# A change to a kernel

A Trainium2 kernel in raw Bass. Each change is traced through the code before it is run; then its result is given, and at the end why.

## The inputs

From the reference program:

~~~python
kernel_name = 'mk_adaln_d1_jaxref_r4_0fc955'
~~~

The reference program's inputs, by name, type and shape:

~~~text
L0_attn_x: float32 [2, 2048, 256]
L0_attn_ln_w: float32 [256]
L0_attn_ln_b: float32 [256]
L0_attn_f_W_in: float32 [1024, 256]
L0_attn_f_W_conv: float32 [512, 4]
L0_attn_f_b_conv: float32 [512]
L0_attn_f_W_x: float32 [48, 512]
L0_attn_f_W_dt: float32 [512, 16]
L0_attn_f_b_dt: float32 [512]
L0_attn_f_A_log: float32 [512, 16]
L0_attn_f_D: float32 [512]
L0_attn_f_W_out: float32 [256, 512]
L0_attn_b_W_in: float32 [1024, 256]
L0_attn_b_W_conv: float32 [512, 4]
L0_attn_b_b_conv: float32 [512]
L0_attn_b_W_x: float32 [48, 512]
L0_attn_b_W_dt: float32 [512, 16]
L0_attn_b_b_dt: float32 [512]
L0_attn_b_A_log: float32 [512, 16]
L0_attn_b_D: float32 [512]
L0_attn_b_W_out: float32 [256, 512]
L0_ffn_gate_w: float32 [8, 256]
L0_ffn_w1: float32 [8, 256, 256]
L0_ffn_b1: float32 [8, 256]
L0_ffn_w2: float32 [8, 256, 256]
L0_ffn_b2: float32 [8, 256]
L0_ffn_w3: float32 [8, 256, 256]
L0_ffn_b3: float32 [8, 256]
L0_ffn_sw1: float32 [512, 256]
L0_ffn_sw2: float32 [512, 256]
L0_ffn_sw3: float32 [256, 512]
L0_c: float32 [2, 256]
L0_wmod: float32 [256, 1536]
~~~

## The kernel

This version passes the check below. Parts that the changes do not touch are left out, as marked.

~~~python
from contextlib import ExitStack
import concourse.bass as bass
from concourse import mybir
ALU = mybir.AluOpType
ACT = mybir.ActivationFunctionType
AX_X = mybir.AxisListType.X
F32 = mybir.dt.float32
U32 = mybir.dt.uint32
I32 = mybir.dt.int32
P = 128
BATCH, SEQ, DM = 2, 2048, 256
DI = 2 * DM
# ... lines 13 to 16 left out
TB = 512
NBLK = BATCH * SEQ // TB
SEG = SEQ // TB
NT = TB // P
KD = DM // P
NC = DI // P
GN = 4
NG = DS // GN
CH = P // GN
UNITS = NC * GN
STEPS = 2 * NBLK
ALL_UNITS = STEPS * UNITS
RING = 6
DBU = 3
NE = 8
EPS = 1e-5
ROWS = 2 * DS
PAIRS = 2 * BATCH * SEQ
TILES = PAIRS // P + NE
T3 = NBLK * NT
UNROLL = 4
FILLS = 9
# ... lines 39 to 60 stand in the diff
    return U + 1 - pool_mults(U)
def pool_mults(U):
    return (U + 1) // GN
def mixer_and_experts(nc, A, out):
    with ExitStack() as top:
        sem = lambda name: top.enter_context(nc.semaphore(name))
        dram = lambda name, shape: nc.dram_tensor(name, shape, F32, kind="Internal").ap()
        xnT_dram = dram("xnT_scratch", (NBLK, P, KD * TB))
# ... lines 69 to 74 stand in the diff
        mod_dram = dram("mod_scratch", (P, BATCH * 4 * DM))
        psum = top.enter_context(nc.psum_tensor("psum", [P, 8, TB], F32))
        keep = lambda name, shape, dt=F32: top.enter_context(nc.sbuf_tensor(name, shape, dt))
        ident = keep("ident", [P, P])
        mix = ExitStack()
        sb2 = lambda name, shape, dt=F32: mix.enter_context(nc.sbuf_tensor(name, shape, dt))
        w_in = sb2("w_in", [P, 2, KD, 2 * DI])
        w_x = sb2("w_x", [P, 2, NC, 48])
        w_dt = sb2("w_dt", [48, DI])
        w_out = sb2("w_out", [P, 2, NC, DM])
        neg_a = sb2("neg_a", [P, 2, UNITS, NG])
        b_conv = sb2("b_conv", [P, 2, NC])
        b_dt = sb2("b_dt", [P, 2, NC])
# ... lines 88 to 108 left out
        xnT_out = sb1("xnT_out", [P, 2, KD, TB])
# ... lines 110 to 114 left out
        xnT = sb2("xnT", [P, 2, KD, TB])
        xc = sb2("xc", [P, 2, NC, TB])
        dt = sb2("dt", [P, NC, TB])
        dtu = sb2("dtu", [P, NC, TB])
        sp_tmp = sb2("sp_tmp", [P, NC, TB])
        t_blk = sp_tmp[:, 0:2, :].rearrange("p a b -> p (a b)")
        x_dbl = sp_tmp[0:48, NC - 1, :]
        xp = sb2("xp", [P, 2, TB + HALO])
        halo = sb2("halo", [P, 2, NC, HALO])
        taps = sb2("taps", [P, 2, TAPS, P])
        sz = sb2("sz", [P, NC, TB])
        b_rep = sb2("b_rep", [P, 2, NG, TB])
        c_rep = sb2("c_rep", [P, 2, NG, TB])
        dt_rep = sb2("dt_rep", [P, 2, GN, TB])
        dtu_rep = sb2("dtu_rep", [P, 1, TB])
        dbu = sb2("dbu", [P, DBU, NG, TB])
        hst = sb2("hst", [P, RING, NG, TB])
        state = sb2("state", [P, 2, UNITS, NG, 1])
        mix.close()
        PS_A, PS_U, PS_Y, PS_P = 0, 4, 5, 6
# ... lines 135 to 156 left out
        h2T_r = sb3("h2T_r", [P, KD, TB])
        h2T_s = sb3("h2T_s", [P, KD, TB])
        g_silu = sb3("g_silu", [P, 2, TB])
# ... lines 160 to 166 left out
        before = sb3("before", [P, P])
# ... lines 168 to 227 left out
        xnT_loaded = [sem("xnT_loaded0"), sem("xnT_loaded1")]
        taps_loaded = [sem("taps_loaded0"), sem("taps_loaded1")]
        bank_full = [sem("bank_full0"), sem("bank_full1")]
        bank_free = [sem("bank_free0"), sem("bank_free1")]
        xp_ready = sem("xp_ready")
        bc_stored = sem("bc_stored")
        b_loaded = sem("b_loaded")
        c_loaded = sem("c_loaded")
        dt_stored = sem("dt_stored")
        dt_loaded = [sem("dt_loaded0"), sem("dt_loaded1")]
        sp_relu = sem("sp_relu")
        sp_exp = sem("sp_exp")
        sp_done = sem("sp_done")
# ... lines 241 to 247 stand in the diff
        scan_done = sem("scan_done")
        prod_done = sem("prod_done")
        state_saved = sem("state_saved")
        chunk_summed = sem("chunk_summed")
        yg_done = sem("yg_done")
        t_loaded = sem("t_loaded")
        t_stored = sem("t_stored")
        zeroed = sem("zeroed")
        fills = sem("fills")
        zeros_set = sem("zeros_set")
        f_gate_loaded = sem("f_gate_loaded")
        f_sw_loaded = sem("f_sw_loaded")
        f_w_loaded = sem("f_w_loaded")
# ... lines 261 to 313 left out
        def wait_apart(eng):
            eng.sem_inc(waited, 1)
        def take_bank(pe, kind, q, index):
            n = BANK_USE[kind, q, index]
# ... lines 318 to 320 left out
        def filled(eng, kind, q, index):
            n = BANK_USE[kind, q, index]
            eng.wait_ge(bank_full[n % 2], n // 2 + 1)
            return PS_P + n % 2, bank_free[n % 2]
        def drained(eng, kind, q, index):
            n = BANK_USE[kind, q, index]
            eng.wait_ge(bank_free[n % 2], n // 2 + 1)
        def mult_ready(eng, U):
            if on_pool(U):
                eng.wait_ge(pool_mult_done, pool_mults(U))
            else:
                eng.wait_ge(vector_mult_done, vector_mults(U))
# ... lines 333 to 335 left out
        def b_ready(eng, U):
            eng.wait_ge(b_loaded, 16 * GN * (U // UNITS + 1))
# ... lines 338 to 355 left out
        def _(sp):
# ... lines 357 to 364 left out
            for dst, name in ((neg_a, "a_log"), (w_in, "w_in"), (w_x, "w_x"), (w_out, "w_out"), (w_dt, "w_dt"),
                              (w_conv, "w_conv"), (b_conv, "b_conv"), (b_dt, "b_dt"), (d_skip, "d_skip")):
# ... lines 367 to 397 left out
            def load_xnT(q):
                if q >= 2:
                    filled(sp, "z", q - 2, 3)
                sp.dma_start(xnT[:, q % 2].rearrange("p k t -> p (k t)"), xnT_dram[block_of(q)]
                             ).then_inc(xnT_loaded[q % 2], 16)
            def load_taps(q, c):
                if NC * q + c >= 2:
                    filled(sp, "conv", *divmod(NC * q + c - 2, NC))
                sp.dma_start(taps[:, c % 2].rearrange("p t m -> p (t m)"), taps_dram[NC * (q % 2) + c]
                             ).then_inc(taps_loaded[c % 2], 16)
            def spread_rows(q):
                drained(sp, "xdbl", q, 0)
                if q >= 2:
                    sp.wait_ge(b_loaded, 16 * GN * (q - 1))
                    sp.wait_ge(c_loaded, 16 * GN * (q - 1))
# ... lines 413 to 416 left out
                if q >= 2:
                    last = UNITS * (q - 1) - 1
# ... lines 419 to 421 left out
                for wide, is_c, loaded in ((b_rep, 0, b_loaded), (c_rep, 1, c_loaded)):
                    for a in range(GN):
                        sp.dma_start(wide[a * CH:(a + 1) * CH, q % 2, :, :],
                                     bc_dram[q % 2, is_c, :, :, a, :].broadcast_to((CH, NG, TB))
                                     ).then_inc(loaded, 16)
            def store_dt(q, c):
                sp.wait_ge(dt_done, NC * q + c + 1)
                if q >= 2:
                    sp.wait_ge(dt_loaded[c % 2], 16 * GN * ((NC * (q - 2) + c) // 2 + 1))
                sp.dma_start(dt_dram[q % 2, c].rearrange("j d t -> (j d) t"), dt[:, c, :]).then_inc(dt_stored, 16)
            def spread_dt(q, c):
                G = NC * q + c
                sp.wait_ge(dt_stored, 16 * (G + 1))
                if G >= 2:
                    sp.wait_ge(exp_done, NG * GN * (G - 1))
# ... lines 437 to 442 stand in the diff
                sp.wait_ge(dt_done, NC * min(q + 1, STEPS - 1) + 2)
                sp.dma_start(t_blk, t_dram[block_of(q)]).then_inc(t_loaded, 16)
            def store_sum(q):
                for b in range(2):
                    drained(sp, "out", q, b)
                sp.dma_start(t_dram[block_of(q)], t_blk).then_inc(t_stored, 16)
            load_xnT(0)
            load_xnT(1)
            for k in range(6):
                load_taps(*divmod(k, NC))
                if k == 3:
                    spread_rows(0)
# ... lines 455 to 460 stand in the diff
                if q + 1 < STEPS:
                    load_taps(q + 1, 2)
# ... lines 463 to 483 stand in the diff
            sp.wait_ge(t_stored, 16 * STEPS)
            meet(sp, 2)
            for dst, name in ((gate, "gate"), (fmod, None)):
                sp.dma_start(dst[:], mod_dram if name is None else A[name]).then_inc(f_gate_loaded, 16)
            def load_block(n, half):
                sp.dma_start(x1[:, rows_of(n), :].rearrange("p t d -> p (t d)"),
                             A["x"][bass.ds(n, 1)].rearrange("k p n -> (k p) n")).then_inc(f_in[half], 16)
                sp.dma_start(tin[:, half].rearrange("p t d -> p (t d)"),
                             t_dram[bass.ds(n, 1)].rearrange("k p n -> (k p) n")).then_inc(f_in[half], 16)
            load_block(0, 0)
            load_block(1, 1)
            for dst, name in ((sw1, "sw1"), (sw2, "sw2"), (sw3, "sw3")):
                sp.dma_start(dst[:], A[name]).then_inc(f_sw_loaded, 16)
# ... lines 497 to 534 left out
        def _(pool):
# ... lines 536 to 542 left out
            for n, away in enumerate(range(-P + CH, P, CH)):
# ... lines 544 to 562 left out
            pool.wait_ge(w_loaded, 16 * 9)
            for D in range(2):
                for c in range(NC):
                    nc.gpsimd.tensor_tensor(
                        taps_out[:, NC * D + c], ident[:].rearrange("p (a m) -> p a m", a=1).broadcast_to((P, TAPS, P)),
                        w_conv[:, D, c, :].rearrange("p (t a) -> p t a", a=1).broadcast_to((P, TAPS, P)),
                        ALU.mult).then_inc(taps_built, 1)
            nc.gpsimd.memset(no_halo[:], 0.0).then_inc(zeroed, 1)
            meet(pool, 1)
            def add_dt(q, c):
                if c == 0:
                    pool.wait_ge(sp_done, q + 1)
                nc.gpsimd.tensor_tensor(dt[:, c, :], dt[:, c, :], sp_tmp[:, c, :], ALU.add).then_inc(dt_done, 1)
# ... lines 576 to 586 stand in the diff
                                        b_rep[:, U // UNITS % 2, :, :], ALU.mult).then_inc(pool_mult_done, 1)
            def weigh(U):
                q = U // UNITS
                if U % UNITS == 0:
                    pool.wait_ge(c_loaded, 16 * GN * (q + 1))
                pool.wait_ge(scan_done, NG * (U + 1))
                pool.wait_ge(state_saved, U + 1)
                h = hst[:, U % RING, :, :]
                nc.gpsimd.tensor_tensor(h, h, c_rep[:, q % 2, :, :], ALU.mult).then_inc(prod_done, 1)
            for c in range(2):
                add_dt(0, c)
# ... lines 598 to 605 stand in the diff
                    add_dt(q, 2)
                if t == 3:
                    step_input(q, 2)
                if t == 4:
# ... lines 610 to 623 stand in the diff
            nc.gpsimd.memset(lower[:], 1.0).then_inc(f_const, 1)
            nc.gpsimd.memset(before[:], 1.0).then_inc(f_const, 1)
            nc.gpsimd.memset(ones[:], 1.0).then_inc(f_const, 1)
            pool.wait_ge(f_const, 4)
            nc.gpsimd.affine_select(out=lower[:], in_=lower[:], compare_op=ALU.is_gt, fill=0.0, base=0,
                                    pattern=[[1, NE], [-1, NE]], channel_multiplier=0).then_inc(f_const, 1)
            nc.gpsimd.affine_select(out=before[:], in_=before[:], compare_op=ALU.is_gt, fill=0.0, base=0,
                                    pattern=[[1, P]], channel_multiplier=-1).then_inc(f_const, 1)
            nc.gpsimd.iota(count_i[:], pattern=[[1, TILES]], base=0, channel_multiplier=0).then_inc(f_count, 1)
            pool.wait_ge(f_count, 1)
            nc.gpsimd.tensor_copy(tile_no[:], count_i[:]).then_inc(f_const, 1)
            pool.wait_ge(f_gate_loaded, 32)
# ... lines 636 to 679 left out
        def _(act):
            act.wait_ge(w_mod_loaded, 16 * 4)
            for k in range(KD):
                for b in range(BATCH):
                    nc.scalar.activation(c_wide[:, k, b, :], cT[:, k, b:b + 1].broadcast_to((P, P)),
                                         ACT.Silu).then_inc(c_ready, 1)
            for b in range(BATCH):
                for j in range(3):
                    act.wait_ge(mod_full, 3 * b + j + 1)
                    nc.scalar.activation(mod[:, b, 2 * j:2 * j + 2, :].rearrange("p a d -> p (a d)"),
                                         psum[:, 3 * b + j, :], ACT.Copy).then_inc(mod_copied, 1)
            for b in range(BATCH):
                act.wait_ge(p1_shift, b + 1)
                with act.Fori(0, SEG * NT) as t:
                    tile = bass.ds(t + b * SEG * NT, 1)
                    nc.scalar.activation(H[:, tile, :].rearrange("p a n -> p (a n)"),
                                         X[:, tile, :].rearrange("p a n -> p (a n)"), ACT.Identity,
                                         scale=rstd[:, 0, tile], bias=shift[:, tile]).then_inc(p1_first, 1)
# ... lines 698 to 700 left out
            for D in range(2):
                for c in range(NC):
                    nc.scalar.activation(diag_d[:, D, c, :], ident[:], ACT.Copy, scale=d_skip[:, D, c:c + 1]
                                         ).then_inc(diag_done, 1)
            def copy_xnT(k):
                for half in range(2):
                    for kd in range(KD):
# ... lines 708 to 710 left out
                        nc.scalar.activation(xnT_out[:, half, kd, :], psum[:, 2 * half + kd, :], ACT.Identity,
                                             scale=ln_w[:, kd:kd + 1], bias=ln_b[:, kd:kd + 1]
# ... lines 713 to 717 left out
            def copy_xp(q, c):
                k = NC * q + c
                D = q % 2
                before, body, after = ((slice(0, HALO), slice(HALO, HALO + TB), slice(TB - HALO, TB)) if D == 0 else
                                       (slice(TB, TB + HALO), slice(0, TB), slice(0, HALO)))
                if k >= 2:
                    filled(act, "conv", *divmod(k - 2, NC))
                if q // 2 % SEG == 0:
                    nc.scalar.activation(xp[:, c % 2, before], no_halo[:], ACT.Copy).then_inc(xp_ready, 1)
                else:
                    act.wait_ge(xp_ready, 3 * (k - 2 * NC + 1))
                    nc.scalar.activation(xp[:, c % 2, before], halo[:, D, c, :], ACT.Copy).then_inc(xp_ready, 1)
                bank, free = filled(act, "x", q, c)
                nc.scalar.activation(xp[:, c % 2, body], psum[:, bank, :], ACT.Copy).then_inc(xp_ready, 1)
# ... lines 732 to 748 stand in the diff
                nc.scalar.activation(x_dbl, psum[0:48, bank, :], ACT.Copy).then_inc(free, 1)
            def softplus(q, c):
                if q > 0:
                    act.wait_ge(dtu_done, NC * (q - 1) + c + 1)
                    act.wait_ge(dt_stored, 16 * (NC * (q - 1) + c + 1))
                if c == 0 and q >= 2:
                    act.wait_ge(t_stored, 16 * (q - 1))
                if c == NC - 1:
                    act.wait_ge(bc_stored, 16 * (q + 1))
                bank, free = filled(act, "dt", q, c)
                nc.scalar.activation(dt[:, c, :], psum[:, bank, :], ACT.Relu,
                                     bias=b_dt[:, q % 2, c:c + 1]).then_inc(sp_relu, 1)
                nc.scalar.activation(sp_tmp[:, c, :], psum[:, bank, :], ACT.Abs,
                                     bias=b_dt[:, q % 2, c:c + 1]).then_inc(free, 1)
                drained(act, "dt", q, c)
                nc.scalar.activation(sp_tmp[:, c, :], sp_tmp[:, c, :], ACT.Exp, scale=-1.0).then_inc(sp_exp, 1)
# ... lines 765 to 776 stand in the diff
                act.wait_ge(scan_done, NG * (U + 1))
                nc.scalar.activation(state[:, q % 2, u, :, :], hst[:, U % RING, :, last:last + 1], ACT.Copy
                                     ).then_inc(state_saved, 1)
            def decay(U, i):
                q, u = divmod(U, UNITS)
                G, j = divmod(U, GN)
                K = NG * U + i
                if j == 0 and i == 0:
                    act.wait_ge(dt_loaded[G % 2], 16 * GN * (G // 2 + 1))
                if K >= 4:
                    act.wait_ge(scan_done, K - 3)
                nc.scalar.activation(psum[:, PS_A + i, :], dt_rep[:, G % 2, j, :], ACT.Exp,
                                     scale=neg_a[:, q % 2, u, i:i + 1]).then_inc(exp_done, 1)
            act.wait_ge(zeroed, 1)
            for pair in range(2):
# ... lines 792 to 805 stand in the diff
                for n in range(NG):
# ... lines 807 to 849 stand in the diff
                for kd in range(KD):
                    act.wait_ge(t_full[kd], use + 1)
                    nc.scalar.activation(dst[:, kd, :], psum[:, kd, :], ACT.Copy).then_inc(t_free[kd], 1)
            def turned_router(n):
                if not (isinstance(n, int) and n == 0):
                    act.wait_ge(f_logits, n)
                copy_turned(h2T_r, turn_router(n))
            def turned_shared(j):
                if not (isinstance(j, int) and j == 0):
                    act.wait_ge(s_u_full, NC * j)
                copy_turned(h2T_s, turn_shared(j))
            def exp_scores(n):
                act.wait_ge(f_shift, n + 1)
                nc.scalar.activation(score[:, rows_of(n), :], score[:, rows_of(n), :], ACT.Exp).then_inc(f_exp, 1)
            def silu_shared(c, j):
# ... lines 865 to 867 left out
                nc.scalar.activation(g_silu[:, c % 2, :], psum[:, 3 + c % 2, :], ACT.Silu).then_inc(s_silu, 1)
# ... lines 869 to 883 left out
            def copy_tile(s, r):
# ... lines 885 to 887 left out
                nc.scalar.activation(xtT[:, r % 2, :], psum[:, r % 2, 0:DM], ACT.Copy).then_inc(xtT_copied, 1)
            def silu_tile(s, r):
# ... lines 890 to 892 left out
                nc.scalar.activation(hs[:, r % 2, :], hx[:, r, 0:DM], ACT.Silu).then_inc(hs_done, 1)
            def copy_hidden(s, r):
# ... lines 895 to 897 left out
                nc.scalar.activation(hsT[:, r % 2, :], psum[:, 4 + r % 2, 0:DM], ACT.Copy).then_inc(hsT_copied, 1)
# ... lines 899 to 912 left out
        def _(dve):
# ... lines 914 to 941 left out
            for n, j in enumerate((2, 5)):
# ... lines 943 to 965 left out
                                            ALU.mult).then_inc(p1_scaled, 1)
            dve.wait_ge(w_loaded, 16 * 9)
            dve.wait_ge(neg_a_done, 1)
            nc.vector.tensor_scalar(neg_a[:], neg_a[:], -1.0, None, ALU.mult).then_inc(w_out_done, 1)
            nc.vector.tensor_scalar(w_out[:], w_out[:], 0.5, None, ALU.mult).then_inc(w_out_done, 1)
            for b in range(BATCH):
                statistics(H, 1, b, h_done)
            for b in range(BATCH):
                dve.wait_ge(p1_rstd, BATCH + b + 1)
                with dve.Fori(0, SEG) as s:
                    for tt in range(NT):
                        normalise(X, H, 1, s * NT + (b * span + tt))
# ... lines 978 to 984 stand in the diff
                    dve.wait_ge(t_loaded, 16 * (q + 1))
                bank, free = filled(dve, "out", q, b)
# ... lines 987 to 993 stand in the diff
                                        psum[:, PS_U:PS_U + 1, :].broadcast_to((P, NG, TB)),
                                        b_rep[:, U // UNITS % 2, :, :], ALU.mult).then_inc(vector_mult_done, 1)
            def scan(U, i):
                q, u = divmod(U, UNITS)
                backward = q % 2 == 1
                if i == 0:
                    mult_ready(dve, U)
                    if U >= RING:
                        dve.wait_ge(chunk_summed, (U - RING) // GN + 1)
                start = 0.0 if q // 2 % SEG == 0 else state[:, q % 2, u, i, :]
                dve.wait_ge(exp_done, NG * U + i + 1)
                nc.vector.tensor_tensor_scan(
                    time_order(hst[:, U % RING, i, :], backward), time_order(psum[:, PS_A + i, :], backward),
                    time_order(dbu[:, U % DBU, i, :], backward), start, ALU.mult, ALU.add).then_inc(scan_done, 1)
            multiply(0)
            for T in range(ALL_UNITS):
                q, t = divmod(T, UNITS)
                if T + 1 < ALL_UNITS and not on_pool(T + 1):
                    multiply(T + 1)
                if t == 4 and q > 0:
# ... lines 1014 to 1026 stand in the diff
            meet(dve, 2)
            def row(n, j, count):
                return fmod[:, bass.ds(n // SEG, 1), j:j + 1, :].rearrange(
                    "p a b d -> p (a b) d").broadcast_to((P, count, DM))
            def norm_statistics(n, k, half):
                dve.wait_ge(f_in[half], 32 * k + 32)
                block_x1 = x1[:, rows_of(n), :]
                nc.vector.tensor_tensor(tin[:, half], tin[:, half], row(n, 0, NT), ALU.mult).then_inc(f_x1, 1)
                dve.wait_ge(f_x1, 2 * n + 1)
                nc.vector.tensor_tensor(block_x1, block_x1, tin[:, half], ALU.add).then_inc(f_x1, 1)
                dve.wait_ge(f_x1, 2 * n + 2)
                for tt in range(NT):
                    nc.vector.bn_stats(fstats[:, tt, :], x1[:, bass.ds(n * NT + tt, 1), :].rearrange(
# ... lines 1040 to 1157 left out
            def scale_tokens(m):
                k, i = divmod(m, NBLK)
# ... lines 1160 to 1240 left out
        def _(pe):
            pe.wait_ge(c_ready, 4)
            for b in range(BATCH):
                for j in range(3):
                    for k in range(KD):
                        ins = nc.tensor.matmul(psum[:, 3 * b + j, :], c_wide[:, k, b, :],
                                               w_mod[:, k, j * TB:(j + 1) * TB], start=(k == 0), stop=(k == KD - 1))
# ... lines 1248 to 1264 left out
            def project_x(q, c):
                if c == 0:
                    pe.wait_ge(xnT_loaded[q % 2], 16 * (q // 2 + 1))
                bank, full = take_bank(pe, "x", q, c)
                for k in range(KD):
                    ins = nc.tensor.matmul(psum[:, bank, :], w_in[:, q % 2, k, c * P:(c + 1) * P],
                                           xnT[:, q % 2, k, :], start=(k == 0), stop=(k == KD - 1))
                ins.then_inc(full, 1)
            def project_z(q, c):
                bank, full = take_bank(pe, "z", q, c)
                for k in range(KD):
                    ins = nc.tensor.matmul(psum[:, bank, :], w_in[:, q % 2, k, DI + c * P:DI + (c + 1) * P],
                                           xnT[:, q % 2, k, :], start=(k == 0), stop=(k == KD - 1))
                ins.then_inc(full, 1)
            def convolve(q, c):
# ... lines 1280 to 1282 left out
                bank, full = take_bank(pe, "conv", q, c)
                for j in range(TAPS):
                    at = j if q % 2 == 0 else HALO - j
                    ins = nc.tensor.matmul(psum[:, bank, :], taps[:, c % 2, j, :], xp[:, c % 2, at:at + TB],
                                           start=(j == 0), stop=(j == TAPS - 1))
                ins.then_inc(full, 1)
            def project_out(q, b):
                if b == 0:
                    pe.wait_ge(yg_done, NC * (q + 1))
                bank, full = take_bank(pe, "out", q, b)
                for half in range(2):
                    tok = slice((2 * b + half) * P, (2 * b + half + 1) * P)
                    for c in range(NC):
                        ins = nc.tensor.matmul(psum[:, bank, half * DM:(half + 1) * DM],
                                               sz[:, c, tok], w_out[:, q % 2, c, :],
# ... lines 1298 to 1305 stand in the diff
                                           start=(c == 0), stop=(c == NC - 1))
                ins.then_inc(full, 1)
            def project_dt(q, c):
                if c == 0:
                    drained(pe, "xdbl", q, 0)
                bank, full = take_bank(pe, "dt", q, c)
                rows = slice(ROWS, ROWS + DR) if q % 2 == 0 else slice(0, DR)
                nc.tensor.matmul(psum[:, bank, :], w_dt[rows, c * P:(c + 1) * P], x_dbl[rows, :],
                                 start=True, stop=True).then_inc(full, 1)
# ... lines 1315 to 1328 stand in the diff
            def sum_chunk(G):
                q, c = divmod(G, NC)
                if G > 0:
                    pe.wait_ge(yg_done, G)
                nc.tensor.matmul(psum[:, PS_Y, :], diag_d[:, q % 2, c, :], xc[:, q % 2, c, :], start=True, stop=False)
                pe.wait_ge(prod_done, GN * (G + 1))
                for i in range(NG):
                    for j in range(GN):
                        ins = nc.tensor.matmul(psum[CH * j:CH * (j + 1), PS_Y, :], same[:, 0:CH],
                                               hst[:, (GN * G + j) % RING, i, :], start=False, stop=(i == NG - 1))
                ins.then_inc(chunk_summed, 1)
            pe.wait_ge(w_out_done, 2)
            pe.wait_ge(diag_done, 2 * NC)
            pe.wait_ge(same_set, 8)
            for pair in range(2):
                for c in (2 * pair, 2 * pair + 1):
                    project_x(0, c)
                for c in (2 * pair, 2 * pair + 1):
                    convolve(0, c)
            project_xdbl(0)
            for c in range(NC):
                project_dt(0, c)
# ... lines 1351 to 1363 stand in the diff
                        convolve(q + 1, 1)
                    if t == 2:
                        project_x(q + 1, 2)
                        project_x(q + 1, 3)
                if t == 3 and q > 0:
# ... lines 1369 to 1381 stand in the diff
                    if t == 7:
                        convolve(q + 1, 3)
                    if t == 8:
                        project_xdbl(q + 1)
# ... lines 1386 to 1394 stand in the diff
                        project_x(q + 2, 1)
                    if t == 15:
                        convolve(q + 2, 0)
            sum_chunk(ALL_UNITS // GN - 1)
            for b in range(2):
                project_out(STEPS - 1, b)
            meet(pe, 2)
            def turn(i, use):
                for kd in range(KD):
                    if use > 0:
                        pe.wait_ge(t_free[kd], use)
                    for tt in range(NT):
                        ins = nc.tensor.transpose(psum[:, kd, tt * P:(tt + 1) * P],
# ... lines 1408 to 1423 left out
            def shared_hidden(c, j):
                for bank, w, free, full in ((3, sw1, s_silu, s_g_full), (5, sw2, s_u, s_u_full)):
                    if NC * j + c > 1:
                        pe.wait_ge(free, NC * j + c - 1)
                    for k in range(KD):
                        ins = nc.tensor.matmul(psum[:, bank + c % 2, :], w[:, k, c * P:(c + 1) * P], h2T_s[:, k, :],
# ... lines 1430 to 1533 left out
def states_on_partitions(w):
    w = w.reshape(NC * GN, CH, NG, GN)
    return w.transpose(3, 1, 0, 2).reshape(P, UNITS, NG)
def lay_out(inputs):
    import numpy as np
    a = {k.replace("L0_", ""): np.asarray(v) for k, v in inputs.items()}
    both = lambda name: (a["attn_f_" + name], a["attn_b_" + name])
    stack = lambda parts: np.stack(parts, axis=1)
    out = {
        "x": a["attn_x"].reshape(NBLK, NT, P, DM).transpose(0, 2, 1, 3).reshape(NBLK, P, NT * DM),
        "cT": on_partitions(a["c"].T),
# ... lines 1545 to 1547 left out
        "w_in": stack([on_partitions(w.T) for w in both("W_in")]),
        "w_x": stack([on_partitions(w.T) for w in (np.concatenate([both("W_x")[0][DR:], both("W_x")[0][:DR]]),
                                                   both("W_x")[1])]),
        "w_dt": np.concatenate([both("W_dt")[1].T, np.zeros((DR, DI), np.float32), both("W_dt")[0].T]),
        "w_out": stack([on_partitions(w.T) for w in both("W_out")]),
        "a_log": stack([states_on_partitions(w) for w in both("A_log")]),
        "w_conv": stack([on_partitions(w) for w in both("W_conv")]),
        "b_conv": stack([on_partitions(w) for w in both("b_conv")]),
        "b_dt": stack([on_partitions(w) for w in both("b_dt")]),
        "d_skip": stack([on_partitions(w) for w in both("D")]),
        "gate": on_partitions(a["ffn_gate_w"].T),
        "sw1": on_partitions(a["ffn_sw1"].T),
        "sw2": on_partitions(a["ffn_sw2"].T),
        "sw3": on_partitions(a["ffn_sw3"].T),
    }
    w = {n: stack([on_partitions(w.T) for w in a["ffn_w" + n]]) for n in "123"}
# ... lines 1564 to 1581 left out
~~~

## The check

Each version is built for the chip and then run in the instruction-level simulator with its race detector on. The run must end, and the outputs must be finite and agree with the reference within bounds. A version can fail by a data race, a semaphore race, a deadlock, NaN or inf, wrong values, a read of memory that it has not written, or a refusal by the build. The simulator fills memory that was never written with NaN and refuses most reads of bytes that still belong to an earlier tile.

## Change 1, to the kernel above

~~~diff
--- before.py
+++ after.py
@@ -39,22 +39,27 @@
 ROUTE = 8
 EARLY = NBLK // 2 - 1
 MIDDLE = 2 * EARLY
+XP_AT = [(14, 2), (15, 0), (3, 0), (3, 2)]
+CONV_AT = [(2, 0), (2, 1), (7, 0), (7, 3)]
+SILU_X_AT = (8, 0)
+Z_AT = [(4, 2), (4, 3), (5, 0), (5, 1)]
+SILU_Z_AT = (5, 3)
+XDBL_AT = (9, 1)
+DT_AT = [(10, 1), (10, 3), (11, 1), (11, 3)]
+LOG_AT = (12, 3)
 def bank_uses():
     uses = [("x", 0, 0), ("x", 0, 1), ("conv", 0, 0), ("conv", 0, 1), ("x", 0, 2), ("x", 0, 3),
             ("conv", 0, 2), ("conv", 0, 3), ("xdbl", 0, 0)] + [("dt", 0, c) for c in range(NC)]
     uses += [("x", 1, 0), ("x", 1, 1), ("conv", 1, 0)]
     for q in range(STEPS):
-        uses += [("conv", q + 1, 1), ("x", q + 1, 2), ("x", q + 1, 3), ("out", q - 1, 0), ("out", q - 1, 1),
-                 ("z", q, 0), ("z", q, 1), ("conv", q + 1, 2), ("conv", q + 1, 3), ("xdbl", q + 1, 0)]
+        uses += [("conv", q + 1, 1), ("x", q + 1, 2), ("x", q + 1, 3), ("out", q - 1, 0), ("out", q - 1, 1)]
+        uses += [("z", q, c) for c in range(NC)]
+        uses += [("conv", q + 1, 2), ("conv", q + 1, 3), ("xdbl", q + 1, 0)]
         uses += [("dt", q + 1, c) for c in range(NC)]
-        uses += [("z", q, 2), ("z", q, 3), ("x", q + 2, 0), ("x", q + 2, 1), ("conv", q + 2, 0)]
+        uses += [("x", q + 2, 0), ("x", q + 2, 1), ("conv", q + 2, 0)]
     uses += [("out", STEPS - 1, 0), ("out", STEPS - 1, 1)]
     return {use: n for n, use in enumerate(u for u in uses if 0 <= u[1] < STEPS)}
 BANK_USE = bank_uses()
-def rep_order():
-    order = [3, 0, 1, 2]
-    return {GN * g + u: GN * g + n for g in range(ALL_UNITS // GN) for n, u in enumerate(order)}
-REP_NO = rep_order()
 def on_pool(U):
     return U % GN == GN - 1
 def vector_mults(U):
@@ -69,6 +74,7 @@
         t_dram = dram("t_scratch", (NBLK, P, NT * DM))
         bc_dram = dram("bc_scratch", (2, 2, 1, NG, GN, TB))
         dt_dram = dram("dt_scratch", (2, NC, GN, CH, TB))
+        dtu_dram = dram("dtu_scratch", (2, CH, TB))
         taps_dram = dram("taps_scratch", (2 * NC, P, TAPS * P))
         slot_dram = dram("slot_scratch", (TILES * P, DM))
         yslot_dram = dram("yslot_scratch", (TILES * P, DM))
@@ -241,7 +247,10 @@
         dt_done = sem("dt_done")
         dtu_done = sem("dtu_done")
         u_full = sem("u_full")
-        dtu_copied = sem("dtu_copied")
+        dtu_stored = sem("dtu_stored")
+        dtu_loaded = sem("dtu_loaded")
+        xc_done = sem("xc_done")
+        sz_done = sem("sz_done")
         pool_mult_done = sem("pool_mult_done")
         vector_mult_done = sem("vector_mult_done")
         exp_done = sem("exp_done")
@@ -437,6 +446,17 @@
                 for a in range(GN):
                     sp.dma_start(dt_rep[a * CH:(a + 1) * CH, c % 2, :, :],
                                  dt_dram[q % 2, c].rearrange("j d t -> d j t")).then_inc(dt_loaded[c % 2], 16)
+            def spread_dtu(q, c):
+                G = NC * q + c
+                sp.wait_ge(dtu_done, G + 1)
+                if G >= 2:
+                    sp.wait_ge(dtu_loaded, 16 * GN * (G - 1))
+                sp.dma_start(dtu_dram[G % 2], dtu[P - CH:P, c, :]).then_inc(dtu_stored, 16)
+                sp.wait_ge(dtu_stored, 16 * (G + 1))
+                if G > 0:
+                    sp.wait_ge(pool_mult_done, G)
+                for a in range(GN):
+                    sp.dma_start(dtu_rep[a * CH:(a + 1) * CH, 0, :], dtu_dram[G % 2]).then_inc(dtu_loaded, 16)
             def load_sum(q):
                 if q > 0:
                     sp.wait_ge(t_stored, 16 * q)
@@ -455,6 +475,7 @@
                     store_dt(0, 0)
                     spread_dt(0, 0)
                     store_dt(0, 1)
+                    spread_dtu(0, 0)
             for q in range(STEPS):
                 spread_dt(q, 1)
                 store_dt(q, 2)
@@ -463,21 +484,25 @@
                     load_taps(q + 1, 3)
                 if q > 0:
                     load_sum(q - 1)
+                spread_dtu(q, 1)
                 spread_dt(q, 2)
                 store_dt(q, 3)
                 if q > 0:
                     store_sum(q - 1)
                 if q + 2 < STEPS:
+                    load_xnT(q + 2)
+                spread_dtu(q, 2)
+                spread_dt(q, 3)
+                if q + 2 < STEPS:
                     load_taps(q + 2, 0)
                     load_taps(q + 2, 1)
-                spread_dt(q, 3)
                 if q + 1 < STEPS:
                     spread_rows(q + 1)
-                if q + 2 < STEPS:
-                    load_xnT(q + 2)
+                spread_dtu(q, 3)
                 if q + 1 < STEPS:
                     store_dt(q + 1, 0)
                     spread_dt(q + 1, 0)
+                    spread_dtu(q + 1, 0)
                     store_dt(q + 1, 1)
             load_sum(STEPS - 1)
             store_sum(STEPS - 1)
@@ -576,11 +601,12 @@
             def step_input(q, c):
                 pool.wait_ge(dt_done, NC * q + c + 1)
                 if q > 0:
-                    pool.wait_ge(u_full, GN * (NC * (q - 1) + c + 1))
+                    pool.wait_ge(u_full, vector_mults(UNITS * (q - 1) + GN * c + 2))
+                    pool.wait_ge(dtu_stored, 16 * (NC * (q - 1) + c + 1))
                 nc.gpsimd.tensor_tensor(dtu[:, c, :], dt[:, c, :], xc[:, q % 2, c, :], ALU.mult).then_inc(dtu_done, 1)
             def multiply(U):
                 n = pool_mults(U)
-                pool.wait_ge(dtu_copied, n)
+                pool.wait_ge(dtu_loaded, 16 * GN * n)
                 b_ready(pool, U)
                 dbu_free(pool, U)
                 nc.gpsimd.tensor_tensor(dbu[:, U % DBU, :, :], dtu_rep[:].broadcast_to((P, NG, TB)),
@@ -598,8 +624,12 @@
                 step_input(0, c)
             for T in range(ALL_UNITS):
                 q, t = divmod(T, UNITS)
+                ahead = q + 1 < STEPS
                 if t % GN == 1:
                     multiply(T + 2)
+                if t == 13 and ahead:
+                    add_dt(q + 1, 0)
+                    step_input(q + 1, 0)
                 if T > 0:
                     weigh(T - 1)
                 if t == 0:
@@ -610,14 +640,9 @@
                     add_dt(q, 3)
                 if t == 7:
                     step_input(q, 3)
-                if q + 1 < STEPS:
-                    if t == 12:
-                        add_dt(q + 1, 0)
-                        step_input(q + 1, 0)
-                    if t == 14:
-                        add_dt(q + 1, 1)
-                    if t == 15:
-                        step_input(q + 1, 1)
+                if t == 15 and ahead:
+                    add_dt(q + 1, 1)
+                    step_input(q + 1, 1)
             weigh(ALL_UNITS - 1)
             meet(pool, 2)
             nc.gpsimd.memset(minus_half3[:], -0.5).then_inc(f_const, 1)
@@ -732,17 +757,25 @@
                 act.wait_ge(xp_ready, 3 * k + 2)
                 nc.scalar.activation(halo[:, D, c, :], xp[:, c % 2, body][:, after], ACT.Copy).then_inc(xp_ready, 1)
                 act.sem_inc(free, 1)
-            def silu_z(q, c):
-                if q > 0:
+            def copy_z(q, c):
+                if c == 0 and q > 0:
                     filled(act, "out", q - 1, 1)
                 bank, free = filled(act, "z", q, c)
-                nc.scalar.activation(sz[:, c, :], psum[:, bank, :], ACT.Silu).then_inc(free, 1)
-            def silu_xc(q, c):
+                nc.scalar.activation(sz[:, c, :], psum[:, bank, :], ACT.Copy).then_inc(free, 1)
+            def silu_z(q):
+                for c in (NC - 2, NC - 1):
+                    drained(act, "z", q, c)
+                nc.scalar.activation(sz[:], sz[:], ACT.Silu).then_inc(sz_done, 1)
+            def copy_conv(q, c):
                 if c == 0 and q >= 2:
                     act.wait_ge(chunk_summed, NC * (q - 1))
                 bank, free = filled(act, "conv", q, c)
-                nc.scalar.activation(xc[:, q % 2, c, :], psum[:, bank, :], ACT.Silu,
+                nc.scalar.activation(xc[:, q % 2, c, :], psum[:, bank, :], ACT.Identity,
                                      bias=b_conv[:, q % 2, c:c + 1]).then_inc(free, 1)
+            def silu_xc(q):
+                for c in (NC - 2, NC - 1):
+                    drained(act, "conv", q, c)
+                nc.scalar.activation(xc[:, q % 2], xc[:, q % 2], ACT.Silu).then_inc(xc_done, 1)
             def copy_x_dbl(q):
                 act.wait_ge(dt_done, NC * q)
                 bank, free = filled(act, "xdbl", q, 0)
@@ -765,12 +798,6 @@
             def softplus_log(q):
                 act.wait_ge(sp_exp, NC * (q + 1))
                 nc.scalar.activation(sp_tmp[:], sp_tmp[:], ACT.Ln, bias=1.0).then_inc(sp_done, 1)
-            def copy_input(U):
-                n = pool_mults(U)
-                act.wait_ge(u_full, REP_NO[U] + 1)
-                if n > 1:
-                    act.wait_ge(pool_mult_done, n - 1)
-                nc.scalar.activation(dtu_rep[:, 0, :], psum[:, PS_U, :], ACT.Copy).then_inc(dtu_copied, 1)
             def save_state(U):
                 q, u = divmod(U, UNITS)
                 last = TB - 1 if q % 2 == 0 else 0
@@ -792,14 +819,14 @@
                 for c in (2 * pair, 2 * pair + 1):
                     copy_xp(0, c)
                 for c in (2 * pair, 2 * pair + 1):
-                    silu_xc(0, c)
+                    copy_conv(0, c)
+            silu_xc(0)
             copy_x_dbl(0)
             for c in range(NC):
                 softplus(0, c)
             softplus_log(0)
             for c in range(2):
                 copy_xp(1, c)
-            copy_input(GN - 1)
             for T in range(ALL_UNITS):
                 q, t = divmod(T, UNITS)
                 ahead = q + 1 < STEPS
@@ -807,43 +834,25 @@
                     if n == 3 and T > 0:
                         save_state(T - 1)
                     decay(T, n)
+                    if (t, n) in Z_AT:
+                        copy_z(q, Z_AT.index((t, n)))
+                    if (t, n) == SILU_Z_AT:
+                        silu_z(q)
                     if ahead:
-                        if (t, n) == (2, 1):
-                            silu_xc(q + 1, 0)
-                            silu_xc(q + 1, 1)
-                        if (t, n) == (3, 0):
-                            copy_xp(q + 1, 2)
-                        if (t, n) == (3, 2):
-                            copy_xp(q + 1, 3)
-                    if (t, n) == (5, 1):
-                        silu_z(q, 0)
-                        silu_z(q, 1)
-                    if ahead:
-                        if (t, n) == (8, 0):
-                            silu_xc(q + 1, 2)
-                            silu_xc(q + 1, 3)
-                        if (t, n) == (9, 0):
+                        if (t, n) in CONV_AT:
+                            copy_conv(q + 1, CONV_AT.index((t, n)))
+                        if (t, n) == SILU_X_AT:
+                            silu_xc(q + 1)
+                        if (t, n) in XP_AT[2:]:
+                            copy_xp(q + 1, XP_AT.index((t, n)))
+                        if (t, n) == XDBL_AT:
                             copy_x_dbl(q + 1)
-                        if (t, n) == (10, 1):
-                            softplus(q + 1, 0)
-                        if (t, n) == (10, 2):
-                            softplus(q + 1, 1)
-                        if (t, n) == (11, 0):
-                            softplus(q + 1, 2)
-                        if (t, n) == (11, 1):
-                            softplus(q + 1, 3)
-                        if (t, n) == (11, 3):
+                        if (t, n) in DT_AT:
+                            softplus(q + 1, DT_AT.index((t, n)))
+                        if (t, n) == LOG_AT:
                             softplus_log(q + 1)
-                    if (t, n) == (12, 1):
-                        silu_z(q, 2)
-                        silu_z(q, 3)
-                    if t % GN == 2 and n == 0 and T + 5 < ALL_UNITS:
-                        copy_input(T + 5)
-                    if q + 2 < STEPS:
-                        if (t, n) == (14, 2):
-                            copy_xp(q + 2, 0)
-                        if (t, n) == (15, 0):
-                            copy_xp(q + 2, 1)
+                    if q + 2 < STEPS and (t, n) in XP_AT[:2]:
+                        copy_xp(q + 2, XP_AT.index((t, n)))
             save_state(ALL_UNITS - 1)
             meet(act, 2)
             def copy_turned(dst, use):
@@ -978,7 +987,7 @@
             meet(dve, 1)
             def gate_y(q, c):
                 dve.wait_ge(chunk_summed, NC * q + c + 1)
-                drained(dve, "z", q, c)
+                dve.wait_ge(sz_done, q + 1)
                 nc.vector.tensor_tensor(sz[:, c, :], psum[:, PS_Y, :], sz[:, c, :], ALU.mult).then_inc(yg_done, 1)
             def add_out(q, b):
                 if b == 0:
@@ -987,7 +996,7 @@
                 dst = t_blk[:, b * TB:(b + 1) * TB]
                 nc.vector.tensor_tensor(dst, dst, psum[:, bank, :], ALU.add).then_inc(free, 1)
             def multiply(U):
-                dve.wait_ge(u_full, REP_NO[U] + 1)
+                dve.wait_ge(u_full, vector_mults(U))
                 b_ready(dve, U)
                 dbu_free(dve, U)
                 nc.vector.tensor_tensor(dbu[:, U % DBU, :, :],
@@ -1014,13 +1023,10 @@
                     add_out(q - 1, 0)
                 for i in range(NG):
                     scan(T, i)
-                    if i == 1:
-                        if t % GN == 2 and t > 2:
-                            gate_y(q, t // GN - 1)
-                        if t == 2 and q > 0:
-                            gate_y(q - 1, NC - 1)
-                        if t == 4 and q > 0:
-                            add_out(q - 1, 1)
+                    if t == 4 and q > 0 and i == 1:
+                        add_out(q - 1, 1)
+                if t % GN == 2 and T > GN:
+                    gate_y(*divmod(T // GN - 1, NC))
             gate_y(STEPS - 1, NC - 1)
             for b in range(2):
                 add_out(STEPS - 1, b)
@@ -1298,8 +1304,7 @@
                                                start=(c == 0), stop=(c == NC - 1))
                 ins.then_inc(full, 1)
             def project_xdbl(q):
-                for c in (NC - 2, NC - 1):
-                    drained(pe, "conv", q, c)
+                pe.wait_ge(xc_done, q + 1)
                 bank, full = take_bank(pe, "xdbl", q, 0)
                 for c in range(NC):
                     ins = nc.tensor.matmul(psum[0:48, bank, :], w_x[:, q % 2, c, :], xc[:, q % 2, c, :],
@@ -1315,14 +1320,10 @@
             def spread_input(U):
                 G, j = divmod(U, GN)
                 c = G % NC
-                if on_pool(U):
+                if j == 0:
                     pe.wait_ge(dtu_done, G + 1)
-                    if G > 0:
-                        pe.wait_ge(vector_mult_done, vector_mults(GN * G - 2))
-                elif j == 0:
-                    pe.wait_ge(dtu_copied, G + 1)
-                else:
-                    pe.wait_ge(vector_mult_done, vector_mults(U - 1))
+                if U > 0:
+                    pe.wait_ge(vector_mult_done, vector_mults(U) - 1)
                 part = slice(CH * j, CH * (j + 1))
                 nc.tensor.matmul(psum[:, PS_U, :], same[part, :], dtu[part, c, :], start=True, stop=True
                                  ).then_inc(u_full, 1)
@@ -1351,13 +1352,12 @@
             project_x(1, 0)
             project_x(1, 1)
             convolve(1, 0)
-            spread_input(GN - 1)
             spread_input(0)
             spread_input(1)
             for T in range(ALL_UNITS):
                 q, t = divmod(T, UNITS)
                 ahead = q + 1 < STEPS
-                if t % GN != 1 and T + 2 < ALL_UNITS:
+                if T + 2 < ALL_UNITS and not on_pool(T + 2):
                     spread_input(T + 2)
                 if ahead:
                     if t == 0:
@@ -1369,13 +1369,10 @@
                     for b in range(2):
                         project_out(q - 1, b)
                 if t == 4:
-                    project_z(q, 0)
-                    project_z(q, 1)
-                if t % GN == 1:
-                    if T > GN:
-                        sum_chunk(T // GN - 1)
-                    if T + 6 < ALL_UNITS:
-                        spread_input(T + 6)
+                    for c in range(NC):
+                        project_z(q, c)
+                if t % GN == 1 and T > GN:
+                    sum_chunk(T // GN - 1)
                 if ahead:
                     if t == 6:
                         convolve(q + 1, 2)
@@ -1386,9 +1383,6 @@
                     if t == 10:
                         for c in range(NC):
                             project_dt(q + 1, c)
-                if t == 11:
-                    project_z(q, 2)
-                    project_z(q, 3)
                 if q + 2 < STEPS:
                     if t == 14:
                         project_x(q + 2, 0)
~~~

### Trace

**Step 1, hunks in order.**
- Slot tables `XP_AT` to `LOG_AT` are new. `bank_uses` places all four z uses together after `out`. `REP_NO` goes.
- `dtu_dram` (2, 32, 512) is new.
- `dtu_copied` goes; `dtu_stored`, `dtu_loaded`, `xc_done` and `sz_done` come.
- SP: `spread_dtu` stores `dtu[96:128, c]` to DRAM and loads it four times into `dtu_rep`. `load_xnT` moves earlier.
- Pool: new waits in `step_input` and `multiply`; the `add_dt`/`step_input` calls move to t = 13 and 15.
- ACT: Silu splits into bank copies and in-place passes over `sz` and `xc`; `copy_input` goes.
- DVE: `gate_y` waits `sz_done` and moves to the end of a unit; `multiply` counts `vector_mults(U)`.
- PE: `project_xdbl` waits `xc_done`; `spread_input` covers only j = 0..2; all z projections run at t = 4.

**Step 2, bank order.** PE issues conv1 (t0), x2, x3 (t2), out0, out1 (t3), z0..z3 (t4), conv2 (t6), conv3 (t7), xdbl (t8), dt0..3 (t10), x0, x1 (t14), conv0 (t15). The table lists the same order. The first step drops `out` with q = -1 and the last drops q+1 and q+2, as the filter `0 <= u[1] < STEPS` does.

**Step 3, counts for PS_U.** `vector_mults(U)` gives 1, 2, 3 for U = 0, 1, 2, then 4 for U = 4. PE raises `u_full` in that order, so `dve.wait_ge(u_full, vector_mults(U))` is exact. Before U = 4, PE waits `vector_mult_done >= 3`, so the multiply of U = 2 has completed and the single bank is not written during a read. U = 1 waits for 1, given by `multiply(0)` before DVE's loop.

**Step 4, can `dtu` be overwritten early?** `step_input(1, 0)` waits `u_full >= vector_mults(2)` = 3 and `dtu_stored >= 16`. For (1, 3) these are `vector_mults(14)` = 12 and 64. Three matmuls and one store per group are all the readers, so both kinds are covered. For j = 1, 2 the `dtu_done` wait stands at j = 0 on the same PE queue.

**Step 5, `dtu_rep` and its semaphores.** G = 0: store, wait 16, four loads to 64; Pool's `multiply(3)` has n = 1 and waits 64. G = 1: `pool_mult_done >= 1` before the loads, so the reader is done. G = 2: the slot `dtu_dram[0]` is stored after `dtu_loaded >= 64`.

Could increments of two groups mix? The Trainium skill's DMA page warns that two DMAs in flight on one semaphore can fill each other's count. Here G's loads follow `pool_mult_done >= G`, and that multiply waited 64·G, so earlier groups have landed. Within a group only the full 64 is awaited. Stores are awaited one at a time. G = 63 ends at 4096 on the same pattern. The four 32-partition loads fill all 128 rows, and both sides are [32, 512].

Do the values match? The removed path multiplied `dtu[96:128]` by `same[96:128]`; the DMA repeats those rows at each 32-partition group. The fill of `same` is left out; the four-group layout agrees with `dt_rep`'s loads.

**Step 6, SP in the prologue.** `spread_dtu(0, 0)` stands before `load_taps(1, 0)`, which PE needs for `convolve(1, 0)`. It needs `dtu_done >= 1`, hence `softplus_log(0)`. ACT issues that before `copy_xp(1, c)`, and PE issues `project_dt(0, c)` before `project_x(1, 0)`. No path leads back to those taps.

**Step 7, SP in a middle step q.** Writing T within the step:
- `spread_dtu(q, 1)` needs Pool's multiply at T = 1; its result is used at T = 5.
- `store_dt(q, 3)` needs Pool t = 4; `store_sum` needs DVE t = 4; `load_xnT(q+2)` needs z3, made at PE t = 4.
- `spread_dtu(q, 2)` needs the multiply at T = 5, used at T = 9.
- `spread_rows(q+1)` needs ACT (9, 1), then `spread_dtu(q, 3)` needs the multiply at T = 9, used at T = 13.
- `store_dt(q+1, 0)` needs Pool t = 13, where `multiply(T + 2)` stands before `add_dt`. `spread_dtu(q+1, 0)` then needs that same multiply, used at T = 17.
- `softplus(q+1, 3)` at (11, 3) waits `bc_stored`, issued in `spread_rows(q+1)` with no need beyond ACT (9, 1).

Every wait points backwards. Lines 413 to 416 and 419 to 421 of `spread_rows` are left out and not judged.

**Step 8, PE blocked at t = 4.** z0 needs `add_out(q-1, 0)`, before DVE's scans of t = 4; z1 needs `add_out(q-1, 1)` after scan i = 1, whose exp is decay (4, 1), ahead of ACT's `copy_z` at (4, 2). z2 and z3 need copies at (4, 2) and (4, 3). `spread_input(T + 2)` is issued before `project_z`, so DVE's `multiply(6)` at t = 5 is fed. PE resumes.

**Step 9, other PE stalls.** x2 and x3 at t = 2 need `copy_conv` at (2, 0) and (2, 1). The (2, 0) copy needs `chunk_summed >= 4q`, from PE t = 1. out0 and out1 need (3, 0) and (3, 2). conv2 and conv3 need the z copies at (5, 0), (5, 1). xdbl waits `xc_done` from (8, 0), after conv copies (7, 0), (7, 3). dt2 and dt3 need (10, 1) and (10, 3); x0 and x1 need (11, 1) and (11, 3). None of these ACT points waits for later PE work.

**Step 10, in-place Silu.** Does `silu_z` read unfinished copies? It waits `drained` for z2 and z3. z0 and z1 share their banks with lower counts, so all four copies are complete. `silu_xc` does the same for conv. Writers of `sz` wait for `out(q-1, 1)` full, after PE's reads; `gate_y` waits `sz_done`. Readers of `xc` on PE follow `xc_done`, and Pool's follow it through xdbl, dt and `sp_done`. Identity with bias then Silu equals the former fused form.

**Step 11, DVE's moved gate.** T = 6 gives `divmod(0, 4)` = (0, 0); T = 16q+2 gives (q-1, 3), before PE's `project_out` at t = 3 needs it. It waits for `sum_chunk` at the preceding T, fed by Pool's `weigh(4g-1)` at T = 4g. PE's next `sum_chunk` waits `yg_done >= G`, so PS_Y is not overwritten. Pool's later `add_dt` at t = 13 waits (12, 3); scan 14 needs only `weigh(11)`, already issued at T = 12. The final gate is kept.

**Step 12, `load_xnT` moved.** Its wait on z(q, 3) covers all reads of `xnT[:, q % 2]` by x and z of step q on the in-order PE queue. The x projections of q+2 still wait `xnT_loaded`.

**Step 13, weighing.** No fault has been followed to an end. The riskiest new access is the DMA write into `dtu_rep`, closed by `sp.wait_ge(pool_mult_done, G)` and `pool.wait_ge(dtu_loaded, 16 * GN * n)`. The remaining risk is a cycle through omitted lines. The forecast is a pass.

Verdict before the run: it passes the check (chance of passing: 87 in 100).

### Result

The version passed the check. It also gave the right result on a Trainium2 chip.

## Why change 1 passed

A near version failed with a data race:

~~~text
PsumBankConflict: PSUM bank conflict (core 0): PE WRITE(psum) and the earlier Activation READ(psum) both use PSUM bank 6, partitions 0-31, and nothing orders them: the earlier instruction is Activation instruction #74 and engine PE is only synchronized with Activation instructions through #72.
Prior Instruction I-4120 : ACT Activation wait:S[bank_full0]>=2 out=[dt.float32@xc_set:[[4096, 128], [1, 512]]] in=[dt.float32@psum_set+3072:[[4096, 128], [1, 512]], dt.float32@b_conv_set:[[8, 128], [1, 1]], 1, 0] func=ActivationFunctionType.Identity  update:S[conv_copied]++1
[cut]
~~~

From that version to this one:

~~~diff
--- before.py
+++ after.py
@@ -250,7 +250,5 @@
         dtu_stored = sem("dtu_stored")
         dtu_loaded = sem("dtu_loaded")
-        conv_copied = sem("conv_copied")
         xc_done = sem("xc_done")
-        z_copied = sem("z_copied")
         sz_done = sem("sz_done")
         pool_mult_done = sem("pool_mult_done")
@@ -764,8 +762,8 @@
                     filled(act, "out", q - 1, 1)
                 bank, free = filled(act, "z", q, c)
-                nc.scalar.activation(sz[:, c, :], psum[:, bank, :], ACT.Copy).then_inc(z_copied, 1)
-                act.sem_inc(free, 1)
+                nc.scalar.activation(sz[:, c, :], psum[:, bank, :], ACT.Copy).then_inc(free, 1)
             def silu_z(q):
-                act.wait_ge(z_copied, NC * (q + 1))
+                for c in (NC - 2, NC - 1):
+                    drained(act, "z", q, c)
                 nc.scalar.activation(sz[:], sz[:], ACT.Silu).then_inc(sz_done, 1)
             def copy_conv(q, c):
@@ -774,8 +772,8 @@
                 bank, free = filled(act, "conv", q, c)
                 nc.scalar.activation(xc[:, q % 2, c, :], psum[:, bank, :], ACT.Identity,
-                                     bias=b_conv[:, q % 2, c:c + 1]).then_inc(conv_copied, 1)
-                act.sem_inc(free, 1)
+                                     bias=b_conv[:, q % 2, c:c + 1]).then_inc(free, 1)
             def silu_xc(q):
-                act.wait_ge(conv_copied, NC * (q + 1))
+                for c in (NC - 2, NC - 1):
+                    drained(act, "conv", q, c)
                 nc.scalar.activation(xc[:, q % 2], xc[:, q % 2], ACT.Silu).then_inc(xc_done, 1)
             def copy_x_dbl(q):
~~~

The easiest place to break is the hand-back of the two shared PSUM banks. Copies out of them are now separate from the Silu passes, so each copy must free its bank when its read has completed. `copy_conv` and `copy_z` do this by attaching `.then_inc(free, 1)` to the activation itself.

The near version attached `conv_copied` there and raised `free` with a trailing `act.sem_inc(free, 1)`. The deciding rule is in the Trainium skill's PSUM page: a sequencer increment can fire once earlier instructions are dispatched; one attached to the engine instruction fires on its completion. The message agrees: the activation updates `S[conv_copied]`, and PE is synchronized with Activation only through #72, not #74. Its `bank_full0>=2` and offset 3072 (bank 6) point to `("conv", 0, 0)`, use 2. The cut message does not name the PE instruction; likely it belongs to use 4, `("x", 0, 2)`, the bank's next. The z lines had the same form; their race is not run.

`copy_xp` keeps `act.sem_inc(free, 1)` safely: `act.wait_ge(xp_ready, 3 * k + 2)` first waits for the body copy's completion.

Because `free` now means completion, `drained` for the last two uses also covers all four copies before each in-place Silu: those uses sit on different banks and the counts include the earlier ones.

The trace in hindsight. The numbers recount: 3 and 12 for the `u_full` waits, 64 and 4096 for `dtu_loaded`, 3 for the `chunk_summed` wait of scan 14.

Step 10 came nearest the deciding point. It rested on `drained` without saying why `free` means completion, namely that it is attached to the activation. Nor did it test the trailing `act.sem_inc(free, 1)` in `copy_xp`. Step 13 ranked the `dtu_rep` load as riskiest instead; its waits do close it.

Steps 5 and 7 leaned on left-out lines, the fill of `same` and parts of `spread_rows`. Step 13's doubt about a cycle through omitted lines is settled: the run ended, and the chip's result was right.

To carry over. When a copy out of a PSUM bank gets a new semaphore, check that the increment which frees the bank is still attached to that copy or to a later activation on the same engine, or that a wait on the copy's completion or an explicit drain stands before a separate `sem_inc`.
